# A change to a kernel

A Trainium2 kernel in raw Bass. Each change is traced through the code before it is run; then its result is given, and at the end why.

## The inputs

From the reference program:

~~~python
kernel_name = 'mk_flamingo_gated_d1_seqx_r4_ab3ac4'
~~~

The reference program's inputs, by name, type and shape:

~~~text
x: float32 [4, 512, 512]
ctx_2048: float32 [4, 512, 512]
g_xattn: float32 [1]
g_ffn: float32 [1]
L0_ffn_Wg: float32 [512, 8]
L0_ffn_w1: float32 [8, 512, 2048]
L0_ffn_w2: float32 [8, 2048, 512]
~~~

## The kernel

This version passes the check below. Parts that the changes do not touch are left out, as marked.

~~~python
from contextlib import ExitStack
import concourse.bass as bass
from concourse import mybir
F32 = mybir.dt.float32
F16 = mybir.dt.float16
I32 = mybir.dt.int32
ALU = mybir.AluOpType
ACT = mybir.ActivationFunctionType
X = mybir.AxisListType.X
P = 128
B, T, D = 4, 512, 512
E, F = 8, 2048
S = B * T
C = 640
MT = T // P
NT = S // P
KD = D // P
NF = F // P
NS = C // P
HALF = C // 2
EPS = 1e-5
FP8_MAX = 448.0
ACT_EPS, W_EPS = 1e-4, 1e-6
EXPONENT = 0x7F800000
TOP_MANTISSA = 0x00400000
SNAP = 2.0 ** 20
SNAP_MIN = 1.5 * 2.0 ** 14
W_TOP = 32.0
W_LEAST = 2.0 ** -100
GATE_SCALE = 2.0 ** 14
SKIP = 4096.0
def need(eng, sem, value):
    if not isinstance(value, int) or value > 0:
        eng.wait_ge(sem, value)
def alone(eng, sem):
    eng.sem_inc(sem, 1)
class Chain:
    def __init__(self, eng, sem, base, steps):
        self.eng, self.sem, self.base, self.steps, self.n = eng, sem, base, steps, 0
    def step(self, ins):
        ins.then_inc(self.sem, 1)
        self.n += 1
        self.eng.wait_ge(self.sem, self.base + self.n)
    def end(self):
        assert self.n == self.steps, (self.n, self.steps)
def build(nc, x, ctx_in, g_xattn, g_ffn, wg, w1, w2, out, xsplit):
    with ExitStack() as stack:
        def sb(name, shape, dt):
            return stack.enter_context(nc.sbuf_tensor(name, shape, dt))
        def ps(name, shape, dt):
            return stack.enter_context(nc.psum_tensor(name, shape, dt))
        def sem(name):
            return stack.enter_context(nc.semaphore(name))
# ... lines 54 to 61 left out
        w1_stage = sb("w1_stage", [P, KD, F], F32)
        w2_stage = sb("w2_stage", [P, NF, D], F32)
        w1_split = sb("w1_split", [P, 2, KD, F], F16)
        KB = 256
        region = sb("region", [P, 102 * KB], F32)
        def cut(start_kib, kib, dt=F32):
            piece = region[:, start_kib * KB:(start_kib + kib) * KB]
            return piece if dt == F32 else piece.bitcast(dt)
        w2_split = cut(0, 32, F16).rearrange("p (h f d) -> p h f d", h=2, f=NF)
        hidden = cut(32, 40, F16).rearrange("p (h f c) -> p h f c", h=2, f=NF)
        xT = cut(72, 10, F16).rearrange("p (j c) -> p j c", j=2 * KD)
        x_slots = cut(82, 10, F16).rearrange("p (s c) -> p s c", s=NS)
        acc = cut(92, 10).rearrange("p (s d) -> p s d", s=NS)
        x_all = cut(0, 32).rearrange("p (i d) -> p i d", i=NT)
# ... lines 76 to 79 left out
        cqT = cut(64, 8).rearrange("p (k t) -> p k t", k=KD)
        xn = cut(72, 8).rearrange("p (m d) -> p m d", m=MT)
        xn_split = cut(80, 8, F16).rearrange("p (m h d) -> p m h d", m=MT, h=2)
        xnT = cut(88, 8).rearrange("p (k t) -> p k t", k=KD)
        logits, prob, chosen, count_a, count_b, pos = (
            cut(96, 3)[:, j * NT * E:(j + 1) * NT * E].rearrange("p (i e) -> p i e", i=NT) for j in range(6))
        ident32 = cut(99, 1)[:, 0:P]
        ident16 = sb("ident16", [P, P], F16)
        before = sb("before", [P, P], F16)
        ones16 = sb("ones16", [P, P], F16)
        lower_e = sb("lower_e", [P, E, E], F32)
        slot_iota = sb("slot_iota", [P, C], F16)
        wg_sb = sb("wg_sb", [P, KD, E], F32)
        gains = sb("gains", [P, 2], F32)
# ... lines 94 to 115 left out
        c_up = sb("c_up", [P, MT * KD], F32)
        chosen16 = sb("chosen16", [P, NT, E], F16)
        row_a = sb("row_a", [P, NT], F32)
        slots = sb("slots", [P, E, NT], F32)
        marks = sb("marks", [P, E, NT, 3], F16)
        slot_now = sb("slot_now", [P, NT], F32)
        marks_now = sb("marks_now", [P, NT, 3], F16)
        onehot = sb("onehot", [P, 2, C], F16)
        found = sb("found", [P, NS, 3], F32)
        empty = sb("empty", [P, NS], F32)
# ... lines 126 to 129 left out
        gate_now = sb("gate_now", [P, NS], F32)
        top1 = sb("top1", [P, NF], F32)
        top2 = sb("top2", [P, KD], F32)
        peak = sb("peak", [P, 2], F32)
# ... lines 134 to 136 left out
        w_unscale = sb("w_unscale", [P, 2], F32)
        above = cut(32, 4).rearrange("p (i e f) -> p i e f", i=NT, e=E)
        equal = cut(36, 4).rearrange("p (i e f) -> p i e f", i=NT, e=E)
        mm1 = [ps(f"mm1_{i}", [P, 2, 512], F32) for i in range(2)]
        mm2 = [ps(f"mm2_{i}", [P, D], F32) for i in range(2)]
        marks_ps = ps("marks_ps", [P, 512], F32)
        xT_ps = ps("xT_ps", [P, 2 * KD, P], F16)
        turn = [mm1[k // 2][:, k % 2, :] for k in range(KD)]
        prod = [mm2[0][:, :], mm2[1][:, :], xT_ps[:, :, :].rearrange("p j t -> p (j t)").bitcast(F32), marks_ps[:, :]]
        logit_ps = marks_ps[:, 0:MT * E].rearrange("p (m e) -> p m e", m=MT)
        within_ps = marks_ps[:, 0:NT * E].rearrange("p (i e) -> p i e", i=NT)
        total_ps = mm1[0][:, 0, 0:NT * E].rearrange("p (i e) -> p i e", i=NT)
        found_ps = marks_ps[:, 0:NS * 3].rearrange("p (s c) -> p s c", s=NS)
        names = """x_first x_rest ctx_landed consts_in w1_in0 w1_in1 w1_in2 w1_in3 w2_in0 w2_in1
        w2_in2 w2_in3 rows_out split_out split_free const_base consts tanh_ready
        x_up_ready x_upped c_up_ready c_upped x_rounded ln1 var1 std1_ready centred ctop ctop_all xq_ready cq_ready xT_turned cT_turned xqT_ready
        cqT_ready prod_done prod_read ln2 var2 std2_ready norm_scale xn_ready xn_hi split_ready
        xnT_turned xnT_ready logits_done logits_read route exp_in exp_out chosen_ready counts_done
        pool_passed dve_passed picked onehot_ready found_done found_read idx_ready
        peak1_in peak1_out peak2_in peak2_out scale1_ready scale2_ready scaling
        peaked now_ready w1_hi w1_lo w2_hi w2_lo mm1_done hidden_hi hidden_done mm2_done combined
        turned_slots xT_ready""".split()
        q = {n: sem(n) for n in names}
        w1_in = [q[f"w1_in{k}"] for k in range(KD)]
# ... lines 161 to 165 left out
        FIND_STEPS, SCALE_STEPS = 3, 3
        WF = NF // KD
        block = stack.enter_context(nc.Block())
        @block.sync
        def _(sp):
# ... lines 171 to 173 left out
            def load_w1(e, after):
                for k in range(KD):
                    if after is not None:
                        sp.wait_ge(q["w1_lo"], after + k + 1)
                    sp.dma_start(w1_stage[:, k, :], w1_t[e, :, k, :]).then_inc(w1_in[k], 16)
            def load_w2(e, after):
                for k in range(KD):
                    if after is not None:
                        sp.wait_ge(q["w2_lo"], after + WF * (k + 1))
                    sp.dma_start(w2_stage[:, WF * k:WF * (k + 1), :],
                                 w2_t[e, :, WF * k:WF * (k + 1), :]).then_inc(w2_in[k], 16)
            def load_context(b):
                sp.wait_ge(q["cT_turned"], b * KD)
                sp.dma_start(cq.rearrange("p (m d) -> p m d", m=MT), ctx_t[b]).then_inc(q["ctx_landed"], 16)
            def store(b):
                sp.wait_ge(q["split_ready"], b + 1)
                sp.dma_start(out_t[b], x_all[:, bass.ds(b * MT, MT), :]).then_inc(q["rows_out"], 16)
                sp.dma_start(xsplit_t[b], xn_split.rearrange("p m h d -> p m (h d)")).then_inc(q["split_out"], 16)
                sp.wait_ge(q["split_out"], 16 * b + 16)
                sp.sem_inc(q["split_free"], 1)
# ... lines 194 to 196 left out
            load_context(1)
            with nc.sync.Fori(1, B - 1) as b:
                load_context(b + 1)
                store(b - 1)
            store(B - 2)
            store(B - 1)
            with nc.sync.Fori(0, E - 1) as e:
                load_w1(e + 1, e * KD)
                load_w2(e + 1, e * NF)
        @block.gpsimd
        def _(pool):
            pool.dma_start(wg_sb[:, :, :], wg_t).then_inc(q["consts_in"], 16)
            pool.dma_start(gains[:, 0:1], g_xattn.unsqueeze(0).broadcast_to([P, 1])).then_inc(q["consts_in"], 16)
            pool.dma_start(gains[:, 1:2], g_ffn.unsqueeze(0).broadcast_to([P, 1])).then_inc(q["consts_in"], 16)
            for t, v in ((ident32, 0.0), (ident16, 0.0), (before, 0.0), (ones16, 1.0), (lower_e, 0.0)):
                last = nc.gpsimd.memset(t[:], v)
            last.then_inc(q["const_base"], 1)
            pool.wait_ge(q["const_base"], 1)
            for t in (ident32, ident16):
                nc.gpsimd.affine_select(out=t[:, :], in_=t[:, :], compare_op=ALU.not_equal, fill=1.0, base=0,
                                        pattern=[[-1, P]], channel_multiplier=1)
            nc.gpsimd.affine_select(out=before[:, :], in_=before[:, :], compare_op=ALU.is_ge, fill=1.0, base=0,
                                    pattern=[[-1, P]], channel_multiplier=1)
            nc.gpsimd.affine_select(out=lower_e[:, :, :], in_=lower_e[:, :, :], compare_op=ALU.is_ge, fill=1.0,
                                    base=0, pattern=[[-1, E], [1, E]], channel_multiplier=0)
            nc.gpsimd.iota(slot_iota[:, :], [[1, C]], base=0, channel_multiplier=0,
                           allow_small_or_imprecise_dtypes=True)
            nc.gpsimd.iota(marks[:, :, :, 0], [[0, E], [P, NT]], base=1, channel_multiplier=1,
                           allow_small_or_imprecise_dtypes=True).then_inc(q["consts"], 1)
            def context_peaks(b):
                pool.wait_ge(q["ctop"], b + 1)
                alone(pool, q["pool_passed"])
                nc.gpsimd.partition_all_reduce(c_all[:, :], c_top[:, :], P,
                                               bass.bass_isa.ReduceOp.max).then_inc(q["ctop_all"], 1)
            context_peaks(0)
            with nc.gpsimd.Fori(1, B) as b:
                context_peaks(b)
            def weight_peak(j, n):
                pool.wait_ge(q[f"peak{j + 1}_in"], n + 1)
                alone(pool, q["pool_passed"])
                nc.gpsimd.partition_all_reduce(peak_all[:, j:j + 1], peak[:, j:j + 1], P,
                                               bass.bass_isa.ReduceOp.max).then_inc(q[f"peak{j + 1}_out"], 1)
            def gather_x(n):
                pool.wait_ge(q["idx_ready"], n + 1)
                alone(pool, q["pool_passed"])
                for s in range(NS):
                    pool.indirect_dma_start(
                        x_slots[:, s, :], None, xsplit,
                        bass.IndirectOffsetOnAxis(ap=row_next[:, s:s + 1], axis=0)).then_inc(x_got[s], 16)
            def gather_acc():
                for s in range(NS):
                    pool.indirect_dma_start(
                        acc[:, s, :], None, out_rows,
                        bass.IndirectOffsetOnAxis(ap=row_next[:, s:s + 1], axis=0)).then_inc(acc_got[s], 16)
            def scatter(e, s):
                pool.wait_ge(q["combined"], e * NS + s + 2)
                alone(pool, q["pool_passed"])
                pool.indirect_dma_start(
                    out_rows, bass.IndirectOffsetOnAxis(ap=back_now[:, s:s + 1], axis=0), acc[:, s, :], None,
                    bounds_check=S - 1, oob_is_err=False).then_inc(rows_back[s], 16)
            weight_peak(0, 0)
            pool.wait_ge(q["rows_out"], 16 * B)
            pool.wait_ge(q["split_out"], 16 * B)
            gather_x(0)
            gather_acc()
            weight_peak(1, 0)
            with nc.gpsimd.Fori(0, E - 1) as e:
                weight_peak(0, e + 1)
                gather_x(e + 1)
                for s in range(NS - 1):
                    scatter(e, s)
                weight_peak(1, e + 1)
                scatter(e, NS - 1)
                for s in range(NS):
                    pool.wait_ge(rows_back[s], 16 * e + 16)
                    alone(pool, q["pool_passed"])
                gather_acc()
            for s in range(NS):
                scatter(E - 1, s)
            for s in range(NS):
                pool.wait_ge(rows_back[s], 16 * E)
        @block.tensor
        def _(pe):
            def turn_inputs(b):
                pe.wait_ge(q["cq_ready"], b + 1)
                for k in range(KD):
                    for m in range(MT):
                        mm = pe.transpose(turn[k][:, m * P:(m + 1) * P], cq[:, (m * KD + k) * P:(m * KD + k + 1) * P],
                                          ident32[:, :])
                    mm.then_inc(q["cT_turned"], 1)
                pe.wait_ge(q["xq_ready"], b + 1)
                for k in range(KD):
                    pe.wait_ge(q["cqT_ready"], b * KD + k + 1)
                    for m in range(MT):
                        mm = pe.transpose(turn[k][:, m * P:(m + 1) * P], xq[:, (m * KD + k) * P:(m * KD + k + 1) * P],
                                          ident32[:, :])
                    mm.then_inc(q["xT_turned"], 1)
                pe.wait_ge(q["xqT_ready"], b * KD + KD)
            def attend(b):
                for m in range(MT):
                    if m == MT - 1:
                        need(pe, q["logits_read"], b)
                    for k in range(KD):
                        mm = pe.matmul(prod[m], xqT[:, k, m * P:(m + 1) * P], cqT[:, k, :],
                                       start=(k == 0), stop=(k == KD - 1))
                    mm.then_inc(q["prod_done"], 1)
            def router(b):
                pe.wait_ge(q["xn_ready"], b + 1)
                for k in range(KD):
                    for m in range(MT):
                        mm = pe.transpose(turn[k][:, m * P:(m + 1) * P], xn[:, m, k * P:(k + 1) * P], ident32[:, :])
                    mm.then_inc(q["xnT_turned"], 1)
                pe.wait_ge(q["xnT_ready"], b * KD + KD)
                for m in range(MT):
                    for k in range(KD):
                        mm = pe.matmul(logit_ps[:, m, :], xnT[:, k, m * P:(m + 1) * P], wg_sb[:, k, :],
                                       start=(k == 0), stop=(k == KD - 1))
                mm.then_inc(q["logits_done"], 1)
            pe.wait_ge(q["consts"], 1)
            turn_inputs(0)
            attend(0)
            pe.wait_ge(q["consts_in"], 48)
            with nc.tensor.Fori(1, B) as b:
                turn_inputs(b)
                router(b - 1)
                attend(b)
            router(B - 1)
            pe.wait_ge(q["chosen_ready"], 1)
            flat = chosen16[:, :, :].rearrange("p i e -> p (i e)")
            pe.matmul(marks_ps[:, 0:NT * E], before[:, :], flat, start=True, stop=True)
            pe.matmul(mm1[0][:, 0, 0:NT * E], ones16[:, :], flat, start=True, stop=True).then_inc(q["counts_done"], 1)
            def find(n, i):
                if i == 0:
                    pe.wait_ge(q["found_read"], n + 1)
                pe.wait_ge(q["onehot_ready"], n * NT + i + 1)
                for s in range(NS):
                    mm = pe.matmul(found_ps[:, s, :], onehot[:, i % 2, s * P:(s + 1) * P], marks_now[:, i, :],
                                   start=(i == 0 and s == 0), stop=(i == NT - 1), skip_group_check=True)
                mm.then_inc(q["found_done"], 1)
            def turn_slots(n, s):
                pe.wait_ge(x_got[s], 16 * n + 16)
                need(pe, q["xT_ready"], n * NS + s)
                for j in range(2 * KD):
                    mm = pe.transpose(xT_ps[:, j, :], x_slots[:, s, j * P:(j + 1) * P], ident16[:, :])
                mm.then_inc(q["turned_slots"], 1)
            for i in range(NT):
                find(0, i)
            for s in range(NS):
                turn_slots(0, s)
            def expert(e, last):
                pe.wait_ge(q["w1_lo"], e * KD + KD)
                pe.wait_ge(q["xT_ready"], e * NS + NS)
                for f in range(NF):
                    pe.wait_ge(q["hidden_done"], e * NF + f + 1)
                    cols = slice(f * P, (f + 1) * P)
                    for k in range(KD):
                        for wh, xh in ((0, 0), (0, 1), (1, 0)):
                            for c in range(2):
                                mm = pe.matmul(mm1[f % 2][:, c, 0:HALF], w1_split[:, wh, k, cols],
                                               xT[:, xh * KD + k, c * HALF:(c + 1) * HALF],
                                               start=(k == 0 and wh + xh == 0), stop=(k == KD - 1 and wh == 1))
                    mm.then_inc(q["mm1_done"], 1)
                    if not last:
                        find(e + 1, f)
                for s in range(NS):
                    if s != 1:
                        pe.wait_ge(q["combined"], e * NS + max(s, 1))
                    for f in range(NF):
                        if s == 0:
                            pe.wait_ge(q["w2_lo"], e * NF + f + 1)
                            pe.wait_ge(q["hidden_done"], e * NF + f + 3)
                        for hh, wh in ((0, 0), (0, 1), (1, 0)):
                            mm = pe.matmul(mm2[s % 2][:, :], hidden[:, hh, f, s * P:(s + 1) * P], w2_split[:, wh, f, :],
                                           start=(f == 0 and hh + wh == 0), stop=(f == NF - 1 and hh == 1))
                    mm.then_inc(q["mm2_done"], 1)
                    if not last:
                        turn_slots(e + 1, s)
            with nc.tensor.Fori(0, E - 1) as e:
                expert(e, False)
            expert(E - 1, True)
        @block.scalar
        def _(act):
            def x_tile(b, m):
                return x_all[:, bass.ds(b * MT + m, 1), :].rearrange("p o d -> p (o d)")
            def split_w1(n, k):
                act.wait_ge(q["scale1_ready"], n + 1)
                nc.scalar.activation(w1_split[:, 0, k, :], w1_stage[:, k, :], ACT.Copy,
                                     scale=w_scale[:, 0:1]).then_inc(q["w1_hi"], 1)
            def copy_turned(b, turned, done, dst):
                for k in range(KD):
                    act.wait_ge(turned, b * KD + k + 1)
                    nc.scalar.activation(dst[:, k, :], turn[k], ACT.Copy).then_inc(done, 1)
            def centre(b):
                act.wait_ge(q["var1"], b + 1)
                nc.scalar.activation(std[:, :], var_eps[:, :], ACT.Sqrt).then_inc(q["std1_ready"], 1)
                for m in range(MT):
                    last = nc.scalar.activation(xq[:, m * D:(m + 1) * D], x_tile(b, m), ACT.Identity,
                                                bias=neg_mean[:, m:m + 1])
                last.then_inc(q["centred"], 1)
            def normalise(b):
                act.wait_ge(q["var2"], b + 1)
                nc.scalar.activation(std_b[:, :], var_eps2[:, :], ACT.Sqrt).then_inc(q["std2_ready"], 1)
                act.wait_ge(q["norm_scale"], b + 1)
                act.wait_ge(q["split_free"], b + 1)
                for m in range(MT):
                    last = nc.scalar.activation(xn[:, m, :], x_tile(b, m), ACT.Identity, bias=shift[:, m:m + 1],
                                                scale=rstd_b[:, m:m + 1])
                last.then_inc(q["xn_ready"], 1)
                act.wait_ge(q["xn_ready"], b + 1)
                nc.scalar.activation(xn_split[:, :, 0, :], xn[:, :, :], ACT.Copy).then_inc(q["xn_hi"], 1)
                copy_turned(b, q["xnT_turned"], q["xnT_ready"], xnT)
            def keep_logits(b):
                act.wait_ge(q["logits_done"], b + 1)
                nc.scalar.activation(logits[:, bass.ds(b * MT, MT), :], logit_ps, ACT.Copy).then_inc(q["logits_read"], 1)
            def up(b):
                act.wait_ge(q["x_up_ready"], b + 1)
                for j in range(MT * KD):
                    last = nc.scalar.activation(xq[:, j * P:(j + 1) * P], xq[:, j * P:(j + 1) * P], ACT.Copy,
                                                scale=x_up[:, j // KD, j % KD:j % KD + 1])
                last.then_inc(q["x_upped"], 1)
            def context_up(b):
                act.wait_ge(q["c_up_ready"], b + 1)
                for j in range(MT * KD):
                    last = nc.scalar.activation(cq[:, j * P:(j + 1) * P], cq[:, j * P:(j + 1) * P], ACT.Copy,
                                                scale=c_up[:, j:j + 1])
                last.then_inc(q["c_upped"], 1)
            def down(b):
                act.wait_ge(q["x_rounded"], b + 1)
                for j in range(MT * KD):
                    last = nc.scalar.activation(xq[:, j * P:(j + 1) * P], xq[:, j * P:(j + 1) * P], ACT.Copy,
                                                scale=x_deq[:, j // KD, j % KD:j % KD + 1])
                last.then_inc(q["xq_ready"], 1)
                copy_turned(b, q["xT_turned"], q["xqT_ready"], xqT)
            centre(0)
            context_up(0)
            up(0)
            act.wait_ge(q["consts_in"], 48)
            nc.scalar.activation(tanhs[:, :], gains[:, :], ACT.Tanh).then_inc(q["tanh_ready"], 1)
            down(0)
            centre(1)
            with nc.scalar.Fori(1, B - 1) as b:
                context_up(b)
                up(b)
                down(b)
                normalise(b - 1)
                centre(b + 1)
                keep_logits(b - 1)
            context_up(B - 1)
            up(B - 1)
            down(B - 1)
            normalise(B - 2)
            keep_logits(B - 2)
            for k in range(2):
                split_w1(0, k)
            normalise(B - 1)
            keep_logits(B - 1)
            for k in range(2, KD):
                split_w1(0, k)
            act.wait_ge(q["exp_in"], 1)
            nc.scalar.activation(prob[:, :, :], prob[:, :, :], ACT.Exp).then_inc(q["exp_out"], 1)
            def copy_slots(n, s):
                act.wait_ge(q["turned_slots"], n * NS + s + 1)
                nc.scalar.activation(xT[:, :, s * P:(s + 1) * P], xT_ps[:, :, :], ACT.Copy).then_inc(q["xT_ready"], 1)
            for s in range(NS):
                copy_slots(0, s)
            def expert(e, last):
                for f in range(NF):
                    act.wait_ge(q["mm1_done"], e * NF + f + 1)
                    nc.scalar.activation(hidden[:, 0, f, :].rearrange("p (c h) -> p c h", c=2),
                                         mm1[f % 2][:, :, 0:HALF], ACT.Relu).then_inc(q["hidden_hi"], 1)
                    if f == 0:
                        act.wait_ge(q["scale2_ready"], e + 1)
                    nc.scalar.activation(w2_split[:, 0, f, :], w2_stage[:, f, :], ACT.Copy,
                                         scale=w_scale[:, 1:2]).then_inc(q["w2_hi"], 1)
                if not last:
                    for s in range(NS):
                        if s < KD:
                            split_w1(e + 1, s)
                        copy_slots(e + 1, s)
            with nc.scalar.Fori(0, E - 1) as e:
                expert(e, False)
            expert(E - 1, True)
        @block.vector
        def _(dve):
            V = nc.vector
# ... lines 482 to 484 left out
            def x_tile(b, m):
                return x_all[:, bass.ds(b * MT + m, 1), :].rearrange("p o d -> p (o d)")
            def over(ap, n):
                return ap.unsqueeze(len(ap.shape)).broadcast_to(list(ap.shape) + [n])
            def blocks(ap):
                return ap.rearrange("p (j d) -> p j d", d=P)
            def round_fp8(ch, data, done=None):
                ch.step(V.tensor_scalar(snap.bitcast(I32), data.bitcast(I32), EXPONENT, TOP_MANTISSA,
                                        ALU.bitwise_and, ALU.bitwise_or))
                ch.step(V.tensor_scalar(snap, snap, SNAP, SNAP_MIN, ALU.mult, ALU.max))
                ch.step(V.tensor_tensor(data, data, snap, ALU.add))
                last = V.tensor_tensor(data, data, snap, ALU.subtract)
                if done is None:
                    ch.step(last)
                else:
                    last.then_inc(done, 1)
            def refine(ch, var, start, work, result):
                ch.step(V.reciprocal(work, start))
                ch.step(V.tensor_tensor(work, var, work, ALU.mult))
                ch.step(V.tensor_tensor(work, start, work, ALU.add))
                ch.step(V.reciprocal(work, work))
                ch.step(V.tensor_scalar(result, work, 2.0, None, ALU.mult))
            def statistics(b, landed):
                ch = Chain(dve, q["ln1"], b * LN1_STEPS, LN1_HEAD)
                dve.wait_ge(landed, 16)
                for m in range(MT):
                    last = V.bn_stats(bn[:, m, :], x_tile(b, m))
                ch.step(last)
                alone(dve, q["dve_passed"])
                for m in range(MT):
                    last = V.bn_aggr(mv[:, m, :], bn[:, m, :])
                ch.step(last)
                V.tensor_scalar(neg_mean[:, :], mv[:, :, 0], -1.0, None, ALU.mult)
                V.tensor_scalar(var_eps[:, :], mv[:, :, 1], EPS, None, ALU.add).then_inc(q["var1"], 1)
                dve.wait_ge(q["ctx_landed"], 16 * b + 16)
                V.tensor_reduce(c_top[:, :], blocks(cq), X, ALU.max, apply_absolute_value=True).then_inc(q["ctop"], 1)
                ch.end()
            def quantise(b):
                ch = Chain(dve, q["ln1"], b * LN1_STEPS + LN1_HEAD, LN1_STEPS - LN1_HEAD)
                dve.wait_ge(q["std1_ready"], b + 1)
                refine(ch, var_eps[:, :], std[:, :], std2[:, :], rstd[:, :])
                dve.wait_ge(q["ctop_all"], b + 1)
                ch.step(V.tensor_scalar(c_all[:, :], c_all[:, :], W_EPS, None, ALU.max))
                V.tensor_scalar(c_deq[:, :, :].rearrange("p m k -> p (m k)"), c_all[:, :], 1.0 / FP8_MAX, None, ALU.mult)
                ch.step(V.reciprocal(c_up[:, :], c_all[:, :]))
                V.tensor_scalar(c_up[:, :], c_up[:, :], FP8_MAX, None, ALU.mult).then_inc(q["c_up_ready"], 1)
                dve.wait_ge(q["centred"], b + 1)
                top = x_top[:, :, :]
                ch.step(V.tensor_reduce(top.rearrange("p m k -> p (m k)"), blocks(xq), X, ALU.max,
                                        apply_absolute_value=True))
                ch.step(V.tensor_tensor(top, top, over(rstd[:, :], KD), ALU.mult))
                ch.step(V.tensor_scalar(x_safe[:, :, :], top, ACT_EPS, None, ALU.max))
                V.tensor_scalar(x_deq[:, :, :], x_safe[:, :, :], 1.0 / FP8_MAX, None, ALU.mult)
                ch.step(V.reciprocal(x_up[:, :, :], x_safe[:, :, :]))
                V.scalar_tensor_tensor(x_up[:, :, :], x_up[:, :, :], FP8_MAX, over(rstd[:, :], KD),
                                       ALU.mult, ALU.mult).then_inc(q["x_up_ready"], 1)
                dve.wait_ge(q["c_upped"], b + 1)
                round_fp8(ch, cq, q["cq_ready"])
                dve.wait_ge(q["cq_ready"], b + 1)
                dve.wait_ge(q["x_upped"], b + 1)
                round_fp8(ch, xq, q["x_rounded"])
                ch.end()
            def scale_context(b):
                for k in range(KD):
                    dve.wait_ge(q["cT_turned"], b * KD + k + 1)
                    V.tensor_tensor(blocks(cqT[:, k, :]), blocks(turn[k]), over(c_deq[:, :, k], P),
                                    ALU.mult).then_inc(q["cqT_ready"], 1)
            def residual(b):
                ch = Chain(dve, q["ln2"], b * LN2_STEPS, LN2_STEPS)
                for m in range(MT):
                    dve.wait_ge(q["prod_done"], b * MT + m + 1)
                    V.scalar_tensor_tensor(x_tile(b, m), prod[m], tanhs[:, 0:1], x_tile(b, m),
                                           ALU.mult, ALU.add).then_inc(q["prod_read"], 1)
                dve.wait_ge(q["prod_read"], b * MT + MT)
                alone(dve, q["dve_passed"])
                for m in range(MT):
                    last = V.bn_stats(bn2[:, m, :], x_tile(b, m))
                ch.step(last)
                alone(dve, q["dve_passed"])
                for m in range(MT):
                    last = V.bn_aggr(mv2[:, m, :], bn2[:, m, :])
                ch.step(last)
                V.tensor_scalar(var_eps2[:, :], mv2[:, :, 1], EPS, None, ALU.add).then_inc(q["var2"], 1)
                dve.wait_ge(q["std2_ready"], b + 1)
                refine(ch, var_eps2[:, :], std_b[:, :], std2_b[:, :], rstd_b[:, :])
                V.scalar_tensor_tensor(shift[:, :], mv2[:, :, 0], -1.0, rstd_b[:, :], ALU.mult,
                                       ALU.mult).then_inc(q["norm_scale"], 1)
                ch.end()
            def finish(b):
                dve.wait_ge(q["xn_hi"], b + 1)
                V.tensor_tensor(xn_split[:, :, 1, :], xn[:, :, :], xn_split[:, :, 0, :],
                                ALU.subtract).then_inc(q["split_ready"], 1)
            def w_peak(n, j):
                parts = (top1, top2)[j]
                V.tensor_reduce(peak[:, j:j + 1], parts[:, :], X, ALU.max).then_inc(q[f"peak{j + 1}_in"], 1)
            def w_scales(n, j, steps):
                ch = Chain(dve, q["scaling"], steps, SCALE_STEPS)
                dve.wait_ge(q[f"peak{j + 1}_out"], n + 1)
                u = unit[:, j:j + 1]
                ch.step(V.tensor_scalar(u, peak_all[:, j:j + 1], W_LEAST, None, ALU.max))
                ch.step(V.tensor_scalar(u.bitcast(I32), u.bitcast(I32), EXPONENT, None, ALU.bitwise_and))
                V.tensor_scalar(w_unscale[:, j:j + 1], u, 1.0 / W_TOP, None, ALU.mult)
                ch.step(V.reciprocal(w_scale[:, j:j + 1], u))
                V.tensor_scalar(w_scale[:, j:j + 1], w_scale[:, j:j + 1], W_TOP, None,
                                ALU.mult).then_inc(q[f"scale{j + 1}_ready"], 1)
                ch.end()
            def peak_w1(n, i):
                if i % (NF // KD) == 0:
                    dve.wait_ge(w1_in[i // (NF // KD)], 16 * n + 16)
                part = w1_stage[:, i // (NF // KD), :].rearrange("p (j f) -> p j f", j=NF // KD)[:, i % (NF // KD), :]
                return V.tensor_reduce(top1[:, i:i + 1], part, X, ALU.max, apply_absolute_value=True)
            def peak_w2(n, k):
                dve.wait_ge(w2_in[k], 16 * n + 16)
                return V.tensor_reduce(top2[:, k:k + 1], w2_stage[:, WF * k:WF * (k + 1), :].rearrange(
                    "p f d -> p (f d)"), X, ALU.max, apply_absolute_value=True)
            def low_w1(n, k):
                dve.wait_ge(q["w1_hi"], n * KD + k + 1)
                V.scalar_tensor_tensor(w1_split[:, 1, k, :], w1_stage[:, k, :], w_scale[:, 0:1], w1_split[:, 0, k, :],
                                       ALU.mult, ALU.subtract).then_inc(q["w1_lo"], 1)
            statistics(0, q["x_first"])
            quantise(0)
            scale_context(0)
            statistics(1, q["x_rest"])
            dve.wait_ge(q["tanh_ready"], 1)
            with nc.vector.Fori(1, B - 1) as b:
                quantise(b)
                scale_context(b)
                residual(b - 1)
                statistics(b + 1, q["x_rest"])
                finish(b - 1)
            quantise(B - 1)
            scale_context(B - 1)
            residual(B - 2)
            finish(B - 2)
            for i in range(NF):
                last = peak_w1(0, i)
            last.then_inc(q["picked"], 1)
            dve.wait_ge(q["picked"], 1)
            w_peak(0, 0)
            w_scales(0, 0, 0)
            residual(B - 1)
            for k in range(2):
                low_w1(0, k)
            finish(B - 1)
            for k in range(2, KD):
                low_w1(0, k)
            dve.wait_ge(q["logits_read"], B)
            ch = Chain(dve, q["route"], 0, None)
            ch.step(V.tensor_reduce(row_a[:, :], logits[:, :, :], X, ALU.max))
            V.tensor_tensor(prob[:, :, :], logits[:, :, :], over(row_a[:, :], E), ALU.subtract).then_inc(q["exp_in"], 1)
            mine = over(logits[:, :, :], E)
            other = logits[:, :, :].unsqueeze(2).broadcast_to([P, NT, E, E])
            ch.step(V.tensor_tensor(above, other, mine, ALU.is_gt))
            ch.step(V.tensor_tensor(equal, other, mine, ALU.is_equal))
# ... lines 639 to 651 left out
            while step < NT:
                V.tensor_copy(dst[:, 0:step, :], src[:, 0:step, :])
                ch.step(V.tensor_tensor(dst[:, step:NT, :], src[:, step:NT, :], src[:, 0:NT - step, :], ALU.add))
                src, dst, step = dst, src, 2 * step
            ch.step(V.tensor_tensor(src[:, :, :], src[:, :, :], total_ps, ALU.subtract))
            ch.step(V.tensor_tensor(pos[:, :, :], src[:, :, :], within_ps, ALU.add))
            ch.step(V.tensor_scalar(count_a[:, :, :], pos[:, :, :], float(C), None, ALU.is_lt))
# ... lines 659 to 665 left out
            ch.step(V.tensor_copy(high, prob[:, :, :]))
            ch.step(V.tensor_tensor(marks[:, :, :, 2].rearrange("p e i -> p i e"), prob[:, :, :], high, ALU.subtract))
            def pick(n, steps):
                V.tensor_copy(slot_now[:, :], slots[:, bass.ds(n, 1), :].rearrange("p o i -> p (o i)"))
                V.tensor_copy(marks_now[:, :, :].rearrange("p i c -> p (i c)"),
                              marks[:, bass.ds(n, 1), :, :].rearrange("p o i c -> p (o i c)")).then_inc(q["picked"], 1)
                dve.wait_ge(q["picked"], steps)
            def onehot_tile(n, i, free):
                if free is not None:
                    dve.wait_ge(q["found_done"], free)
                V.tensor_scalar(onehot[:, i % 2, :], slot_iota[:, :], slot_now[:, i:i + 1], None,
                                ALU.is_equal).then_inc(q["onehot_ready"], 1)
# ... lines 678 to 691 left out
            for i in range(NT):
                onehot_tile(0, i, i - 1 if i >= 2 else None)
            read_list(0)
            for k in range(KD):
# ... lines 696 to 700 left out
            def expert(e, last):
                n = e + 1
                if not last:
                    pick(n, e + 4)
                for f in range(NF):
                    if not last:
                        onehot_tile(n, f, n * NT + f - 1)
                    dve.wait_ge(q["hidden_hi"], e * NF + f + 1)
                    V.scalar_tensor_tensor(hidden[:, 1, f, :].rearrange("p (c h) -> p c h", c=2),
                                           mm1[f % 2][:, :, 0:HALF], 0.0,
                                           hidden[:, 0, f, :].rearrange("p (c h) -> p c h", c=2),
                                           ALU.max, ALU.subtract).then_inc(q["hidden_done"], 1)
                    dve.wait_ge(q["w2_hi"], e * NF + f + 1)
                    V.scalar_tensor_tensor(w2_split[:, 1, f, :], w2_stage[:, f, :], w_scale[:, 1:2],
                                           w2_split[:, 0, f, :], ALU.mult, ALU.subtract).then_inc(q["w2_lo"], 1)
                    if not last:
                        ins = peak_w1(n, f)
                        if f == NF - 1:
                            ins.then_inc(q["peaked"], 1)
                            dve.wait_ge(q["peaked"], e * 2 + 1)
                            w_peak(n, 0)
                for s in range(NS):
                    dve.wait_ge(acc_got[s], 16 * e + 16)
                V.tensor_scalar(gate_now[:, :], gate_next[:, :], w_unscale[:, 0:1], w_unscale[:, 1:2],
                                ALU.mult, ALU.mult)
                V.tensor_copy(back_now[:, :], back_next[:, :]).then_inc(q["now_ready"], 1)
                dve.wait_ge(q["now_ready"], e + 1)
                if not last:
                    read_list(n)
                    w_scales(n, 0, (e + 1) * 2 * SCALE_STEPS)
                for s in range(NS):
                    if not last:
                        if s < KD:
                            low_w1(n, s)
                        if s > 0:
                            ins = peak_w2(n, s - 1)
                        if s == NS - 1:
                            ins.then_inc(q["peaked"], 1)
                            dve.wait_ge(q["peaked"], e * 2 + 2)
                            w_peak(n, 1)
                    dve.wait_ge(q["mm2_done"], e * NS + s + 1)
                    V.scalar_tensor_tensor(acc[:, s, :], mm2[s % 2][:, :], gate_now[:, s:s + 1], acc[:, s, :],
                                           ALU.mult, ALU.add).then_inc(q["combined"], 1)
                if not last:
                    w_scales(n, 1, (e + 1) * 2 * SCALE_STEPS + SCALE_STEPS)
            with nc.vector.Fori(0, E - 1) as e:
                expert(e, False)
            expert(E - 1, True)
_INS = ["x", "ctx_2048", "g_xattn", "g_ffn", "L0_ffn_Wg", "L0_ffn_w1", "L0_ffn_w2"]
def kernel(**inputs):
    import numpy as np
    import concourse.bacc as bacc
    from concourse.bass_utils import run_bass_kernel_spmd as run
    nc = bacc.Bacc("TRN2", target_bir_lowering=False, num_devices=1)
    arrays, args = {}, []
    for name in _INS:
        a = np.ascontiguousarray(inputs[name])
        arrays["in_" + name] = a
        args.append(nc.dram_tensor("in_" + name, a.shape, mybir.dt.from_np(a.dtype), kind="ExternalInput").ap())
    args.append(nc.dram_tensor("out_0", (B, T, D), F32, kind="ExternalOutput").ap())
    args.append(nc.dram_tensor("x_split", (S, 2 * D), F16, kind="Internal").ap())
# ... lines 762 to 764 left out
~~~

## The check

Each version is built for the chip and then run in the instruction-level simulator with its race detector on. The run must end, and the outputs must be finite and agree with the reference within bounds. A version can fail by a data race, a semaphore race, a deadlock, NaN or inf, wrong values, a read of memory that it has not written, or a refusal by the build. The simulator fills memory that was never written with NaN and refuses most reads of bytes that still belong to an earlier tile. The race detector takes semaphore waits and drains, with what follows from them, as order. Queue order serves between TensorE's matmuls and transposes, except in the row-tile case below; on another engine it does not order a compute instruction's write after an earlier compute instruction's read, whatever the distance. It also counts as data races, when nothing orders them, two engines on one PSUM bank and 32-partition quadrant, reads included; two matmuls from different row tiles of one tiling mode into one bank and quadrant; and two Pool instructions in which different Q7 cores both read or both write the same 16 partitions, the cores being counted from each operand's start partition. A wait on an engine's compute instruction covers its earlier compute instructions. Most reads of SBUF or PSUM bytes last written under another tensor's name are refused, padding included.

## Change 1, to the kernel above

~~~diff
--- before.py
+++ after.py
@@ -143,6 +143,7 @@
         xT_ps = ps("xT_ps", [P, 2 * KD, P], F16)
         turn = [mm1[k // 2][:, k % 2, :] for k in range(KD)]
         prod = [mm2[0][:, :], mm2[1][:, :], xT_ps[:, :, :].rearrange("p j t -> p (j t)").bitcast(F32), marks_ps[:, :]]
+        xT_banks = [xT_ps, mm2[0][:, :].bitcast(F16).rearrange("p (j t) -> p j t", j=2 * KD)]
         logit_ps = marks_ps[:, 0:MT * E].rearrange("p (m e) -> p m e", m=MT)
         within_ps = marks_ps[:, 0:NT * E].rearrange("p (i e) -> p i e", i=NT)
         total_ps = mm1[0][:, 0, 0:NT * E].rearrange("p (i e) -> p i e", i=NT)
@@ -228,9 +229,16 @@
                 alone(pool, q["pool_passed"])
                 nc.gpsimd.partition_all_reduce(c_all[:, :], c_top[:, :], P,
                                                bass.bass_isa.ReduceOp.max).then_inc(q["ctop_all"], 1)
+            def low_rows(b):
+                pool.wait_ge(q["xn_hi"], b + 1)
+                alone(pool, q["pool_passed"])
+                nc.gpsimd.tensor_tensor(xn_split[:, :, 1, :], xn[:, :, :], xn_split[:, :, 0, :],
+                                        ALU.subtract).then_inc(q["split_ready"], 1)
             context_peaks(0)
-            with nc.gpsimd.Fori(1, B) as b:
-                context_peaks(b)
+            context_peaks(1)
+            with nc.gpsimd.Fori(1, B - 1) as b:
+                context_peaks(b + 1)
+                low_rows(b - 1)
             def weight_peak(j, n):
                 pool.wait_ge(q[f"peak{j + 1}_in"], n + 1)
                 alone(pool, q["pool_passed"])
@@ -254,7 +262,9 @@
                 pool.indirect_dma_start(
                     out_rows, bass.IndirectOffsetOnAxis(ap=back_now[:, s:s + 1], axis=0), acc[:, s, :], None,
                     bounds_check=S - 1, oob_is_err=False).then_inc(rows_back[s], 16)
+            low_rows(B - 2)
             weight_peak(0, 0)
+            low_rows(B - 1)
             pool.wait_ge(q["rows_out"], 16 * B)
             pool.wait_ge(q["split_out"], 16 * B)
             gather_x(0)
@@ -292,21 +302,24 @@
                                           ident32[:, :])
                     mm.then_inc(q["xT_turned"], 1)
                 pe.wait_ge(q["xqT_ready"], b * KD + KD)
-            def attend(b):
-                for m in range(MT):
+            def attend(b, logits):
+                for m in range(MT):
+                    need(pe, q["prod_read"], (b - 1) * MT + m + 1)
                     if m == MT - 1:
-                        need(pe, q["logits_read"], b)
+                        need(pe, q["logits_read"], logits)
                     for k in range(KD):
                         mm = pe.matmul(prod[m], xqT[:, k, m * P:(m + 1) * P], cqT[:, k, :],
                                        start=(k == 0), stop=(k == KD - 1))
                     mm.then_inc(q["prod_done"], 1)
-            def router(b):
+            def router(b, logits=None):
                 pe.wait_ge(q["xn_ready"], b + 1)
                 for k in range(KD):
                     for m in range(MT):
                         mm = pe.transpose(turn[k][:, m * P:(m + 1) * P], xn[:, m, k * P:(k + 1) * P], ident32[:, :])
                     mm.then_inc(q["xnT_turned"], 1)
                 pe.wait_ge(q["xnT_ready"], b * KD + KD)
+                if logits is not None:
+                    pe.wait_ge(q["logits_read"], logits)
                 for m in range(MT):
                     for k in range(KD):
                         mm = pe.matmul(logit_ps[:, m, :], xnT[:, k, m * P:(m + 1) * P], wg_sb[:, k, :],
@@ -314,13 +327,17 @@
                 mm.then_inc(q["logits_done"], 1)
             pe.wait_ge(q["consts"], 1)
             turn_inputs(0)
-            attend(0)
+            attend(0, 0)
             pe.wait_ge(q["consts_in"], 48)
-            with nc.tensor.Fori(1, B) as b:
+            with nc.tensor.Fori(1, B - 1) as b:
                 turn_inputs(b)
                 router(b - 1)
-                attend(b)
-            router(B - 1)
+                attend(b, b)
+            turn_inputs(B - 1)
+            attend(B - 1, B - 2)
+            pe.wait_ge(q["prod_read"], B * MT)
+            router(B - 2)
+            router(B - 1, B - 1)
             pe.wait_ge(q["chosen_ready"], 1)
             flat = chosen16[:, :, :].rearrange("p i e -> p (i e)")
             pe.matmul(marks_ps[:, 0:NT * E], before[:, :], flat, start=True, stop=True)
@@ -333,16 +350,16 @@
                     mm = pe.matmul(found_ps[:, s, :], onehot[:, i % 2, s * P:(s + 1) * P], marks_now[:, i, :],
                                    start=(i == 0 and s == 0), stop=(i == NT - 1), skip_group_check=True)
                 mm.then_inc(q["found_done"], 1)
-            def turn_slots(n, s):
+            def turn_slots(n, s, into=xT_ps, free=None):
                 pe.wait_ge(x_got[s], 16 * n + 16)
-                need(pe, q["xT_ready"], n * NS + s)
+                need(pe, q["xT_ready"], n * NS + s if free is None else free)
                 for j in range(2 * KD):
-                    mm = pe.transpose(xT_ps[:, j, :], x_slots[:, s, j * P:(j + 1) * P], ident16[:, :])
+                    mm = pe.transpose(into[:, j, :], x_slots[:, s, j * P:(j + 1) * P], ident16[:, :])
                 mm.then_inc(q["turned_slots"], 1)
             for i in range(NT):
                 find(0, i)
             for s in range(NS):
-                turn_slots(0, s)
+                turn_slots(0, s, xT_banks[s % 2], s - 1)
             def expert(e, last):
                 pe.wait_ge(q["w1_lo"], e * KD + KD)
                 pe.wait_ge(q["xT_ready"], e * NS + NS)
@@ -362,6 +379,8 @@
                     if s != 1:
                         pe.wait_ge(q["combined"], e * NS + max(s, 1))
                     for f in range(NF):
+                        if not last and f == NF // 2 and s < NS:
+                            turn_slots(e + 1, s)
                         if s == 0:
                             pe.wait_ge(q["w2_lo"], e * NF + f + 1)
                             pe.wait_ge(q["hidden_done"], e * NF + f + 3)
@@ -369,8 +388,6 @@
                             mm = pe.matmul(mm2[s % 2][:, :], hidden[:, hh, f, s * P:(s + 1) * P], w2_split[:, wh, f, :],
                                            start=(f == 0 and hh + wh == 0), stop=(f == NF - 1 and hh == 1))
                     mm.then_inc(q["mm2_done"], 1)
-                    if not last:
-                        turn_slots(e + 1, s)
             with nc.tensor.Fori(0, E - 1) as e:
                 expert(e, False)
             expert(E - 1, True)
@@ -404,7 +421,6 @@
                 last.then_inc(q["xn_ready"], 1)
                 act.wait_ge(q["xn_ready"], b + 1)
                 nc.scalar.activation(xn_split[:, :, 0, :], xn[:, :, :], ACT.Copy).then_inc(q["xn_hi"], 1)
-                copy_turned(b, q["xnT_turned"], q["xnT_ready"], xnT)
             def keep_logits(b):
                 act.wait_ge(q["logits_done"], b + 1)
                 nc.scalar.activation(logits[:, bass.ds(b * MT, MT), :], logit_ps, ACT.Copy).then_inc(q["logits_read"], 1)
@@ -434,31 +450,33 @@
             nc.scalar.activation(tanhs[:, :], gains[:, :], ACT.Tanh).then_inc(q["tanh_ready"], 1)
             down(0)
             centre(1)
+            context_up(1)
             with nc.scalar.Fori(1, B - 1) as b:
-                context_up(b)
                 up(b)
                 down(b)
                 normalise(b - 1)
+                copy_turned(b - 1, q["xnT_turned"], q["xnT_ready"], xnT)
                 centre(b + 1)
+                context_up(b + 1)
                 keep_logits(b - 1)
-            context_up(B - 1)
             up(B - 1)
             down(B - 1)
             normalise(B - 2)
+            copy_turned(B - 2, q["xnT_turned"], q["xnT_ready"], xnT)
+            normalise(B - 1)
+            split_w1(0, 0)
             keep_logits(B - 2)
-            for k in range(2):
+            copy_turned(B - 1, q["xnT_turned"], q["xnT_ready"], xnT)
+            for k in range(1, KD):
                 split_w1(0, k)
-            normalise(B - 1)
             keep_logits(B - 1)
-            for k in range(2, KD):
-                split_w1(0, k)
             act.wait_ge(q["exp_in"], 1)
             nc.scalar.activation(prob[:, :, :], prob[:, :, :], ACT.Exp).then_inc(q["exp_out"], 1)
-            def copy_slots(n, s):
+            def copy_slots(n, s, bank=xT_ps):
                 act.wait_ge(q["turned_slots"], n * NS + s + 1)
-                nc.scalar.activation(xT[:, :, s * P:(s + 1) * P], xT_ps[:, :, :], ACT.Copy).then_inc(q["xT_ready"], 1)
+                nc.scalar.activation(xT[:, :, s * P:(s + 1) * P], bank[:, :, :], ACT.Copy).then_inc(q["xT_ready"], 1)
             for s in range(NS):
-                copy_slots(0, s)
+                copy_slots(0, s, xT_banks[s % 2])
             def expert(e, last):
                 for f in range(NF):
                     act.wait_ge(q["mm1_done"], e * NF + f + 1)
@@ -570,10 +588,6 @@
                 V.scalar_tensor_tensor(shift[:, :], mv2[:, :, 0], -1.0, rstd_b[:, :], ALU.mult,
                                        ALU.mult).then_inc(q["norm_scale"], 1)
                 ch.end()
-            def finish(b):
-                dve.wait_ge(q["xn_hi"], b + 1)
-                V.tensor_tensor(xn_split[:, :, 1, :], xn[:, :, :], xn_split[:, :, 0, :],
-                                ALU.subtract).then_inc(q["split_ready"], 1)
             def w_peak(n, j):
                 parts = (top1, top2)[j]
                 V.tensor_reduce(peak[:, j:j + 1], parts[:, :], X, ALU.max).then_inc(q[f"peak{j + 1}_in"], 1)
@@ -611,22 +625,17 @@
                 scale_context(b)
                 residual(b - 1)
                 statistics(b + 1, q["x_rest"])
-                finish(b - 1)
             quantise(B - 1)
             scale_context(B - 1)
             residual(B - 2)
-            finish(B - 2)
             for i in range(NF):
                 last = peak_w1(0, i)
             last.then_inc(q["picked"], 1)
             dve.wait_ge(q["picked"], 1)
             w_peak(0, 0)
+            residual(B - 1)
             w_scales(0, 0, 0)
-            residual(B - 1)
-            for k in range(2):
-                low_w1(0, k)
-            finish(B - 1)
-            for k in range(2, KD):
+            for k in range(KD):
                 low_w1(0, k)
             dve.wait_ge(q["logits_read"], B)
             ch = Chain(dve, q["route"], 0, None)
~~~

### Trace

**Step 1. Hunks in order.**
- `xT_banks`: a list of `xT_ps` and an F16 view of bank `mm2_0`, 8 x 128 F16 = 2048 bytes.
- Pool: new `low_rows(b)` (reads `xn` and `xn_split` half 0, writes half 1, increments `split_ready`). The peaks loop is shifted by one, with tail calls around `weight_peak(0, 0)`.
- PE: `attend` gains `prod_read` waits and an explicit logits count; `router` gains an optional `logits_read` wait. The tail becomes turn(3), attend(3), wait `prod_read` 16, router(2), router(3).
- PE: `turn_slots(0, s)` alternates banks. In `expert` it moves to f = 8 inside the mm2 group.
- ACT: `copy_turned` leaves `normalise`, `context_up(b + 1)` moves ahead of `keep_logits(b - 1)`, and the tail is reordered. `copy_slots` takes a bank.
- DVE: `finish` is removed, and `w_scales(0, 0, 0)` moves after `residual(B - 1)`.

**Step 2. Pool counts and operands.** The peaks are 0, 1, then b = 1, 2 gives 2, 3: four in all. `low_rows` runs 0, 1, then 2 and 3: four `split_ready` increments, as the stores need. The new `tensor_tensor` has only SBUF operands, all starting at partition 0, shaped [128, 4, 512], with elementwise fp32 compute and an F16 output. Core k keeps to its own partitions in it, so no cross-core overlap arises. `xn` is complete because `xn_hi` is incremented by ACT after the `xn` writes and half 0.

**Step 3. Can low_rows(b) overwrite rows still being stored?** `normalise(b)` waits `split_free` b+1 before writing, and `xn_hi` follows it. SP raises `split_free` in `store` after `split_out` completes. The starting increment must be in omitted lines, since `normalise(0)` already needs 1 in the passing code. Pool's read of `xn` at b is also covered: `split_ready` leads to the store, then `split_free`, then `normalise(b + 1)`. `store(b)` reads `x_all` after `split_ready`. DVE's write reaches it through `norm_scale`, ACT's `xn_hi` and Pool. Ordered.

**Step 4. Waits lost with finish.** DVE no longer waits `xn_hi`. Could `residual(b)` overwrite `rstd_b` or `shift` while `normalise(b - 1)` reads them? In `residual(b)`, `dve.wait_ge(q["std2_ready"], b + 1)` precedes `refine` and `shift`. That Sqrt follows all of `normalise(b - 1)` on ACT, and a wait on it covers the earlier ones. `var_eps2` is written before that wait, but its only ACT reader is the previous Sqrt, for which `residual(b - 1)` waited. `std_b` is rewritten by ACT only after the wait for `norm_scale` b, in the first `xn` work of the previous batch. All three close, the last batch included.

**Step 5. Loop trip b = 1, deadlock search.** ACT: `up(1)`, `down(1)`, `normalise(0)`, copy, `centre(2)`, `context_up(2)`, `keep_logits(0)`. `context_up(2)` needs `c_up_ready` 3 from `quantise(2)`. That needs `std1_ready` 3 (already issued by `centre(2)`), `ctop_all` 3 and `statistics(2)`. `statistics(2)` needs `ctx_landed` 48, that is, `cT_turned` 8 from `turn_inputs(1)`. `residual(0)` before it needs attend(0) and `std2_ready` 1. Nothing there needs attend(1), which is the one waiting for `logits_read` 1. Pool's `context_peaks(2)` precedes `low_rows(0)`; `statistics(2)` does not wait for `low_rows(0)`, because SP issues `load_context(2)` before `store(0)`. No cycle.

Trip b = 2: `load_context(3)` follows `store(0)`, which needs `low_rows(0)` from Pool's first trip. `context_up(3)` then uses `ctop_all` 4 from Pool's second trip. It closes likewise.

**Step 6. Earlier context_up: hazards on cq, c_up, c_all.** `c_up_ready` follows DVE's `c_top` read of `cq` and the `c_up` write. `c_up` is rewritten in `quantise(b + 1)` after `quantise(b)` waited `c_upped`. `c_all` is rewritten by Pool after `ctop`, which follows DVE's last use of it. `cq` reloads wait for `cT_turned`. Held.

**Step 7. attend counts.** Batch 0 gives values -3 to 0, all integers, so `need` emits nothing. For b = 1 the values are 1 to 4, from `residual(0)`. For batch 3 they are 9 to 12, from `residual(2)`, which needs only attend(2) and `normalise(2)`. At m = 3 the wait is `logits_read` 2: the last router so far is router(1), so 2 is exact.

**Step 8. PE tail against ACT and DVE.** PE waits `prod_read` 16, reached in the first part of `residual(3)`, before its `std2_ready` wait. DVE reaches it after `residual(2)` and the `w1` peaks. Then router(2) transposes and ACT `copy_turned(2)` runs. ACT `normalise(3)` then issues the Sqrt that frees `residual(3)`. It waits `split_free` 4 from `store(2)`, fed by `low_rows(2)`, which precedes `weight_peak(0, 0)`. `split_w1(0, 0)` needs `w_scales`, now after `residual(3)`; Pool's peak result does not need `low_rows(3)`. `keep_logits(2)` needs router(2), whose `xnT_ready` 12 is already met. `copy_turned(3)` and router(3) follow. DVE waits `w1_hi` 2, which needs only ACT and PE there. No cycle.

**Step 9. Tail buffers.** `normalise(3)` overwrites `xn` after `copy_turned(2)` waited all of router(2)'s transposes. `copy_turned(3)` overwrites `xnT` after `keep_logits(2)` waited `logits_done` 3. router(3) rewrites `turn` after `xnT_ready` 12, and `logit_ps` after `logits_read` 3. router(2)'s writes to `marks_ps` follow DVE's prod[3] read through `prod_read` 16; without it they would collide with DVE in one bank.

**Step 10. Alternating slot banks.** s = 0 uses `xT_ps` and s = 1 uses `mm2_0`, both free since `prod_read` 16. s = 2 waits `xT_ready` 1 (copy 0 done); s = 3 waits 2 (copy 1); s = 4 waits 3 (copy 2). ACT reads the same bank order. Input and output are both F16, and the view stays under the name `mm2_0`. `expert(0)` waits `xT_ready` 5 before reusing the bank, and its first matmul has start set.

**Step 11. turn_slots at f = 8.** It writes only `xT_ps`, so the open group in `mm2[s % 2]` keeps its written bits. At s = 0 it needs `x_got[0]` for e+1, from `read_list`, whose body is partly left out. It sits in DVE before any mm2 result is used, after the f loop. PE's hidden and find work is all issued by then, and the f loop needs nothing from mm2. At s the wait is `xT_ready` (e+1)*5+s, from ACT copy s-1. That copy needs `split_w1(s - 1)`, which waits only for the scale. For s from 1 to 3, DVE's combine of s needs `w1_hi` s+1, which needs turn s-1. `xT` is overwritten only after `turned_slots`, behind all mm1 reads.

**Step 12. Region reuse.** x gathers (82 to 92 KiB) and `xT` (72 to 82) overlay `xn`, `xn_split` and `xnT`. `gather_x` follows `split_out` 64, hence `low_rows(3)`, and `idx_ready`, which lies after router(3). DVE's route writes wait `logits_read` 4.

**Step 13. Weighing.** No fault was found. The riskiest new accesses are router(2)'s write to `marks_ps`, closed by `pe.wait_ge(q["prod_read"], B * MT)`, and the transposes into `mm2_0`, closed by that line and the `s - 1` counts. The remaining doubt lies in omitted lines and in Pool's mixed-dtype subtract. The forecast is a pass.

Verdict before the run: it passes the check (chance of passing: 88 in 100).

### Result

The version passed the check.

## Why change 1 passed

A near version failed with a data race:

~~~text
PsumBankConflict: PSUM bank conflict (core 0): PE WRITE(mm2_0) and the earlier DVE READ(mm2_0) both use PSUM bank 4, partitions 0-31, and nothing orders them: the earlier instruction is DVE instruction #191 and engine PE is only synchronized with DVE instructions through #190.
[cut]
~~~

From that version to this one:

~~~diff
--- before.py
+++ after.py
@@ -305,4 +305,5 @@
             def attend(b, logits):
                 for m in range(MT):
+                    need(pe, q["prod_read"], (b - 1) * MT + m + 1)
                     if m == MT - 1:
                         need(pe, q["logits_read"], logits)
@@ -311,5 +312,5 @@
                                        start=(k == 0), stop=(k == KD - 1))
                     mm.then_inc(q["prod_done"], 1)
-            def router(b):
+            def router(b, logits=None):
                 pe.wait_ge(q["xn_ready"], b + 1)
                 for k in range(KD):
@@ -318,4 +319,6 @@
                     mm.then_inc(q["xnT_turned"], 1)
                 pe.wait_ge(q["xnT_ready"], b * KD + KD)
+                if logits is not None:
+                    pe.wait_ge(q["logits_read"], logits)
                 for m in range(MT):
                     for k in range(KD):
@@ -335,6 +338,5 @@
             pe.wait_ge(q["prod_read"], B * MT)
             router(B - 2)
-            pe.wait_ge(q["logits_read"], B - 1)
-            router(B - 1)
+            router(B - 1, B - 1)
             pe.wait_ge(q["chosen_ready"], 1)
             flat = chosen16[:, :, :].rearrange("p i e -> p (i e)")
@@ -420,5 +422,4 @@
                 act.wait_ge(q["xn_ready"], b + 1)
                 nc.scalar.activation(xn_split[:, :, 0, :], xn[:, :, :], ACT.Copy).then_inc(q["xn_hi"], 1)
-                copy_turned(b, q["xnT_turned"], q["xnT_ready"], xnT)
             def keep_logits(b):
                 act.wait_ge(q["logits_done"], b + 1)
@@ -455,4 +456,5 @@
                 down(b)
                 normalise(b - 1)
+                copy_turned(b - 1, q["xnT_turned"], q["xnT_ready"], xnT)
                 centre(b + 1)
                 context_up(b + 1)
@@ -461,11 +463,12 @@
             down(B - 1)
             normalise(B - 2)
+            copy_turned(B - 2, q["xnT_turned"], q["xnT_ready"], xnT)
             normalise(B - 1)
-            for k in range(2):
+            split_w1(0, 0)
+            keep_logits(B - 2)
+            copy_turned(B - 1, q["xnT_turned"], q["xnT_ready"], xnT)
+            for k in range(1, KD):
                 split_w1(0, k)
-            keep_logits(B - 2)
             keep_logits(B - 1)
-            for k in range(2, KD):
-                split_w1(0, k)
             act.wait_ge(q["exp_in"], 1)
             nc.scalar.activation(prob[:, :, :], prob[:, :, :], ACT.Exp).then_inc(q["exp_out"], 1)
~~~

The risky place is `attend(B - 1, B - 2)`, now issued before `router(B - 2)`. Its first matmul writes `prod[0]`, which is bank `mm2_0`, while DVE's `residual(B - 2)` may still be reading that bank.

In the passing kernel `router(b - 1)` stood before `attend(b)`. Its `pe.wait_ge(q["xn_ready"], b + 1)` led back through `norm_scale` to the residual's reads. The loop trips keep that order, but the tail does not. `turn_inputs(B - 1)` takes PE's knowledge of DVE only as far as `cqT_ready` 16, the last instruction of `scale_context(B - 1)`. The next DVE instruction is the first residual read.

The message fits exactly: PE is synchronized through #190, and the unordered read of `mm2_0` is #191. Counting DVE's compute instructions from 1 gives the same: four `statistics` of 11, four `quantise` of 23, four `scale_context` of 4 and two `residual` of 19 make 190, so #191 is the first read in `residual(2)`.

The added line `need(pe, q["prod_read"], (b - 1) * MT + m + 1)` closes it. For b = 3 it waits for 9, 10, 11 and 12, one for each product bank. Those increments come from `residual(2)`, which needs `attend(2)` and not `attend(3)`, so no cycle arises.

The deciding rule is in the message and in the Trainium skill's PSUM page: two engines on one bank and quadrant need an order, because the hardware does not arbitrate.

The trace in hindsight. Step 7 holds the deciding line and its counts 9 to 12, but never says that the tail removed the `xn_ready` protection. Step 13 ranks other accesses as riskiest.

Step 7 is false in "needs only attend(2) and normalise(2)". The `prod_read` increments come before the `std2_ready` wait, so `normalise(2)` is not needed. They do stand behind `quantise(3)` and `scale_context(3)` on DVE. This is harmless, since `attend(3)` already waits for those results.

Step 3 rested on an unseen first `split_free` increment, and step 11 on the partly left-out `read_list`. The pass settles both for the checker, and also the doubt about Pool's mixed-dtype subtract.

To carry over. When a matmul group is moved ahead of a block on PE, list the waits in that block which ordered another engine's reads of the group's PSUM banks, and check that a wait at the new place covers the reads of each bank.
